# A change to a kernel

A Trainium2 kernel in raw Bass. Each change is traced through the code before it is run; then its result is given, and at the end why.

## The reference

~~~python
import numpy as np
import jax
import jax.numpy as jnp
def _softmax(x, axis=-1):
    return jax.nn.softmax(x, axis=axis)
def _gelu(x):
    return jax.nn.gelu(x, approximate=True)
def _silu(x):
    return jax.nn.silu(x)
def _sigmoid(x):
    return jax.nn.sigmoid(x)
def _layernorm(x, axis=-1, eps=1e-05):
    m = jnp.mean(x, axis=axis, keepdims=True)
    v = jnp.var(x, axis=axis, keepdims=True)
    return (x - m) / jnp.sqrt(v + eps)
def _scatter_add(tgt, idx, src, axis=0):
    return tgt.at[idx].add(src)
def _segment_sum(src, seg, n):
    return jax.ops.segment_sum(src, seg, n)
kernel_name = 'mk_adj_preln_d1_adj_r2_a7ce50'
def setup_inputs(seed: int=0):
    np.random.seed(seed)
    _w = jnp.asarray
    def _rec_inputs():
        import jax
        import jax.numpy as jnp
        _gk = jax.random.key(seed)
        x = -0.0005207 + 1.001 * jax.random.normal(jax.random.fold_in(_gk, 1), (8192, 128), jnp.float32)
        _w = (1.0 + jnp.arange(8192, dtype=jnp.float32)) ** (-0.5)
        _w = _w / _w.mean()
        _pij = jnp.clip(0.000488281 * _w[:, None] * _w[None, :], 0.0, 1.0)
        _a = jax.random.uniform(jax.random.fold_in(_gk, 2), (8192, 8192)) < _pij
        _a = jnp.logical_or(_a, jnp.eye(8192, dtype=bool))
        _af = _a.astype(jnp.float32)
        _af = _af * jax.random.uniform(jax.random.fold_in(_gk, 3), (8192, 8192), jnp.float32, 0.05, 1)
        adj = _af
        return (x, adj)
    x, adj = _rec_inputs()
    def _L0_gnn_setup():
        import jax, jax.numpy as jnp
        import numpy as np
        N = 4096
        D_IN = 128
        D_OUT = 128
        key = jax.random.key(seed)
        k1, k2, k3 = jax.random.split(key, 3)
        x = jax.random.normal(k1, (N, D_IN), dtype=jnp.float32)
        adj = jax.random.uniform(k2, (N, N), dtype=jnp.float32)
        W = jax.random.normal(k3, (D_OUT, D_IN), dtype=jnp.float32) * (1.0 / np.sqrt(D_IN))
        return {'x': x, 'adj': adj, 'W': W}
    _L0_gnn_all = _L0_gnn_setup()
    _L0_gnn_in = {k: v for k, v in _L0_gnn_all.items() if k in ('W',)}
    del _L0_gnn_all
    return {'x': x, 'adj': adj, 'L0_gnn_W': _L0_gnn_in['W']}
def reference(x, adj, L0_gnn_W):
    import jax
    import jax.numpy as jnp
    def _L0_gnn_ref(x, adj, W):
        import jax, jax.numpy as jnp
        import numpy as np
        N = 4096
        D_IN = 128
        D_OUT = 128
        A_hat = adj + jnp.eye(adj.shape[0], dtype=adj.dtype)
        d_inv_sqrt = jnp.sum(A_hat, axis=1) ** (-0.5)
        A_norm = d_inv_sqrt[:, None] * A_hat * d_inv_sqrt[None, :]
        support = x @ W.T
        out = A_norm @ support
        return jax.nn.relu(out)
    h = jnp.maximum(_layernorm(x, axis=-1), 0.0)
    x = x + _L0_gnn_ref(h, adj, L0_gnn_W)
    return x
_drawn_inputs = setup_inputs
def setup_inputs(seed=0):
    import zlib
    import numpy as np
    out = dict(_drawn_inputs(seed))
    spreads = {}
    factors = {}
    for name, (base, spread) in spreads.items():
        noise = np.random.default_rng([zlib.crc32(name.encode()), seed]).standard_normal(out[name].shape)
        drawn = base * np.exp(spread * noise) if base else spread * noise
        out[name] = jnp.asarray(drawn.astype(out[name].dtype))
    for name, factor in factors.items():
        out[name] = (out[name] * factor).astype(out[name].dtype)
    return out
~~~

## The kernel

This version passes the check below.

~~~python
import concourse.bass as bass
from concourse import mybir
from contextlib import ExitStack
F32 = mybir.dt.float32
BF16 = mybir.dt.bfloat16
ALU = mybir.AluOpType
ACT = mybir.ActivationFunctionType
AXX = mybir.AxisListType.X
P = 128
Q = 32
NQ = P // Q
SUB = 4
B = P * SUB
M = B // Q
RUN = 4
BAND = 3
RAW = 5
POOL = 14
NACC = 6
EARLY = False
BACKLOG = 20
HELP = 3
US_PER_MB = {1: 4.9, 2: 3.9, 3: 3.5, 4: 3.3}
US_LAND = 2.5
US_BLOCK = 3.45
US_FOLD, US_MIX, US_DEGREE, US_SCALE = 0.9, 0.9, 0.4, 2.4
US_MIX_LAG = 4.0
class Run:
    def __init__(self, strip, first, width, kept, summed):
        self.strip, self.first, self.width, self.kept, self.summed = strip, first, width, kept, summed
        self.columns = range(first, first + width)
        self.homes = None
        self.number = None
class Plan:
    def __init__(self, G):
        self.G = G
        last_kept = [min(g + BAND, G - 1) for g in range(G)]
        lower, band, far, again = [], [], [], []
        for g in range(G):
            split = g // RUN * RUN
            lower.append([Run(g, a, RUN, True, True) for a in range(0, split, RUN)])
            band.append([Run(g, a, min(RUN, last_kept[g] + 1 - a), True, True)
                         for a in range(split, last_kept[g] + 1, RUN)])
            beyond = range(last_kept[g] + 1, G, RUN)
            far.append([Run(g, a, min(RUN, G - a), False, True) for a in beyond])
            again.append([Run(g, a, min(RUN, G - a), True, False) for a in beyond])
        self.near_runs = [len(lower[g]) + len(band[g]) for g in range(G)]
        self.far_runs = [len(far[g]) for g in range(G)]
        for g in range(G):
            for k, r in enumerate(lower[g] + band[g]):
                r.number = k
            for k, r in enumerate(far[g]):
                r.number = k
        self.has_again = [bool(again[g]) for g in range(G)]
        again = [r for g in range(G) for r in again[g]]
        rows_left = [G] * G
        sums_left = [NQ * (len(lower[g]) + len(band[g]) + len(far[g])) for g in range(G)]
        self.loads = []
        self.blocks = []
        self.sessions = []
        events = []
        ready = [None] * G
        raw_busy = [None] * RAW
        raw_free_at = [0.0] * RAW
        pool_owner = [None] * POOL
        flight, to_turn, to_sum, waiting, units, later = [], [], [], [], [], []
        act_jobs, dve_jobs, pe_jobs = [], [], []
        holder = {}
        bank_free = [(0.0, b, None) for b in range(NACC)]
        parked = set()
        t, step = 10.0, 0.1
        dma = t
        act = dve = pe = 0.0
        run, part, g = None, 0, 0
        started = -1
        finish_at = fetched_at = 0.0
        stored_at = []
        def put(at, *what):
            events.append((at, len(events), what))
        def known(r):
            return all(ready[b] is not None for b in r.columns)
        def done(n, what, at):
            later.append((at, "raw", (n, what)))
            i = self.loads[n][0].strip
            if what == "sum":
                sums_left[i] -= 1
                if not sums_left[i]:
                    dve_jobs.append((at, US_FOLD, "fold", i))
        def end_session(i, at):
            s = holder.pop(i)
            if not rows_left[i]:
                s["how"] = "gather"
                dve_jobs.append((at, 0.7, "gather", s["no"]))
            elif i in parked:
                s["how"] = "merge"
                dve_jobs.append((at, 0.7, "merge", s["no"]))
            else:
                s["how"] = "park"
                parked.add(i)
                act_jobs.append((at, 0.6, "park", s["no"]))
        def pick(jobs):
            for k, job in enumerate(jobs):
                if job[0] <= t:
                    return jobs.pop(k)
            return None
        while len(self.blocks) < G * G or dve_jobs or act_jobs or pe_jobs or holder:
            t += step
            assert t < 4000
            for x in [x for x in later if x[0] <= t]:
                later.remove(x)
                if x[1] == "home":
                    pool_owner[x[2]] = None
                else:
                    n, what = x[2]
                    raw_busy[n % RAW].discard(what)
                    if not raw_busy[n % RAW]:
                        raw_busy[n % RAW] = None
                        raw_free_at[n % RAW] = t
            for x in [x for x in flight if x[0] <= t]:
                flight.remove(x)
                n = x[1]
                if self.loads[n][0].kept:
                    to_turn.append(n)
                    if self.loads[n][0].strip in self.loads[n][0].columns:
                        put(t, "eye", n)
                if self.loads[n][0].summed:
                    to_sum.append([n, SUB])
            if dma <= t and raw_busy[len(self.loads) % RAW] is None:
                if run is None:
                    while g < G and not (lower[g] or band[g] or far[g]):
                        g += 1
                    if g < G and g > started:
                        started = g
                        put(t, "x", g)
                        dve_jobs.append((t + 12, 2.2, "normalise", g))
                        dma += 1.2
                    near = {id(r): r for r in [self.loads[n][0] for n in to_turn] + [self.loads[x[1]][0] for x in flight]
                            if r.kept and known(r)}
                    backlog = SUB * (len(units) + sum(r.width for r in near.values()))
                    free = [(lower[h], r) for h in range(g, G if EARLY else min(g + 1, G)) for r in lower[h] if known(r)]
                    if EARLY or g == G:
                        free += [(again, r) for r in again if known(r)]
                    chosen = None
                    if free and (backlog < BACKLOG or g == G or not (far[g] or band[g])):
                        chosen = free[0]
                    elif g < G and far[g]:
                        chosen = (far[g], far[g][0])
                    elif g < G and band[g]:
                        chosen = (band[g], band[g][0])
                    if chosen:
                        chosen[0].remove(chosen[1])
                        run, part = chosen[1], 0
                if run is not None:
                    n = len(self.loads)
                    fetched_at = max(fetched_at, raw_free_at[n % RAW])
                    put(fetched_at, "fetch", n)
                    dma = max(dma, t - step) + US_PER_MB[run.width] * run.width / 4
                    raw_busy[n % RAW] = {k for k, on in (("turn", run.kept), ("sum", run.summed)) if on}
                    self.loads.append((run, part))
                    flight.append((dma + US_LAND, n))
                    part += 1
                    if part == NQ:
                        run = None
            if dve <= t:
                job = pick(dve_jobs)
                n = to_turn[0] if to_turn else None
                r = self.loads[n][0] if to_turn else None
                if r is not None and r.homes is None:
                    spare = [k for k in range(POOL) if pool_owner[k] is None]
                    if len(spare) >= r.width:
                        fits = [k for k in spare if all(k + c in spare for c in range(r.width))]
                        r.homes = [fits[0] + c for c in range(r.width)] if fits else spare[:r.width]
                        for k in r.homes:
                            pool_owner[k] = r
                if job:
                    _, took, what, arg = job
                    put(t, what, arg)
                    dve = max(dve, t - step) + took
                    if what == "fold":
                        pe_jobs.append((dve + US_MIX_LAG, US_MIX, "mix", arg))
                    elif what == "degree":
                        put(dve + 0.2, "scale", arg)
                        ready[arg] = dve + US_SCALE + 0.2
                    elif what == "normalise":
                        put(dve, "spread", arg)
                        act_jobs.append((dve + 1.5, 2.0, "hidden", arg))
                    else:
                        s = self.sessions[arg]
                        bank_free.append((dve, s["bank"], s))
                        if what == "gather":
                            pe_jobs.append((max(dve + 0.2, finish_at), 2.2, "project", s["row"]))
                            finish_at = max(dve + 0.2, finish_at) + 5.0
                elif r is not None and r.homes is not None:
                    put(t, "turn", n)
                    dve = max(dve, t - step) + 0.17 + r.width * B / 960
                    to_turn.pop(0)
                    done(n, "turn", dve)
                    if self.loads[n][1] == NQ - 1:
                        waiting += [(r, c, dve) for c in r.columns]
                elif len(to_sum) > HELP:
                    n = to_sum.pop(1)[0]
                    put(t, "sum", n, None)
                    dve = max(dve, t - step) + 0.14 + self.loads[n][0].width * B / 960
                    done(n, "sum", dve)
            if act <= t:
                job = pick(act_jobs)
                if job:
                    _, took, what, arg = job
                    put(t, what, arg)
                    act = max(act, t - step) + took
                    if what == "park":
                        s = self.sessions[arg]
                        bank_free.append((act, s["bank"], s))
                    elif what == "finish":
                        put(max([t - 4.0] + [at + 0.01 for at in stored_at[-2:-1]]), "again_x", arg)
                        put(act, "add", arg)
                        stored_at.append(max([act + 4.0] + stored_at[-1:]))
                        put(stored_at[-1], "store", arg)
                elif to_sum:
                    x = to_sum[0]
                    n = x[0]
                    put(t, "sum", n, SUB - x[1])
                    act = max(act, t - step) + 0.22 + self.loads[n][0].width * P / 1200
                    x[1] -= 1
                    if not x[1]:
                        to_sum.pop(0)
                        done(n, "sum", act)
            units += [x for x in waiting if ready[x[1]] is not None and max(ready[x[1]], x[2]) <= t]
            waiting = [x for x in waiting if ready[x[1]] is None or max(ready[x[1]], x[2]) > t]
            if pe <= t:
                job = pick(pe_jobs)
                open_bank = [b for b in bank_free if b[0] <= t]
                able = [x for x in units if x[0].strip in holder] if not open_bank else units
                if job:
                    _, took, what, arg = job
                    put(t, what, arg)
                    pe = max(pe, t - step) + took
                    if what == "mix":
                        dve_jobs.append((pe + 0.2, US_DEGREE, "degree", arg))
                    else:
                        act_jobs.append((pe + 0.2, 1.9, "finish", arg))
                elif able:
                    x = able[0]
                    units.remove(x)
                    r, c = x[:2]
                    i = r.strip
                    if i not in holder:
                        open_bank.sort(key=lambda b: b[0])
                        bank_free.remove(open_bank[0])
                        s = dict(no=len(self.sessions), row=i, bank=open_bank[0][1], former=open_bank[0][2],
                                 begin=len(self.blocks))
                        self.sessions.append(s)
                        holder[i] = s
                    s = holder[i]
                    s["end"] = len(self.blocks)
                    put(t, "block", len(self.blocks))
                    home = r.homes[c - r.first]
                    self.blocks.append((r, c, s, home))
                    pe = max(pe, t - step) + US_BLOCK
                    later.append((pe, "home", home))
                    rows_left[i] -= 1
                    if not rows_left[i]:
                        end_session(i, pe + 0.2)
            for i in list(holder):
                idle = not any(x[0].strip == i for x in units)
                soon = any(x[0].strip == i for x in waiting)
                if len(holder) == NACC and idle and not soon and not any(b[0] <= t + 4 for b in bank_free):
                    end_session(i, max(t, pe) + 0.2)
                elif idle and not soon and rows_left[i] and self.done_with(i, g, again, rows_left[i]):
                    end_session(i, max(t, pe) + 0.2)
        self.timeline = [what for _, _, what in sorted(events)]
        self.us = t
    def done_with(self, i, g, again, left):
        return not EARLY and left == sum(r.width for r in again if r.strip == i) and g < self.G
def gcn_kernel(nc, x, adj, w, out):
    N, D = x.shape
    G = N // B
    EPS = 1e-5
    plan = Plan(G)
    loads, blocks, timeline = plan.loads, plan.blocks, plan.timeline
    assert Q * SUB == P == D and G * B == N and NQ == SUB
    x_v = x.rearrange("(q g t c) d -> g q c t d", q=NQ, t=SUB, c=Q)
    out_v = out.rearrange("(q g t c) d -> g q c t d", q=NQ, t=SUB, c=Q)
    adj_v = adj.rearrange("(a g u r) (q e) -> g a q r u e", a=NQ, g=G, u=SUB, r=Q, q=NQ)
    ctx = ExitStack()
    with ctx:
        def sb(name, shape, dt=F32):
            return ctx.enter_context(nc.sbuf_tensor(name, shape, dt))
        def pb(name):
            return ctx.enter_context(nc.psum_tensor(name, [P, B], F32))
        def sem(name):
            return ctx.enter_context(nc.semaphore(name))
        KEEP = G if EARLY else 2
        parks = [e[1] for e in timeline if e[0] == "park"]
        merges = [e[1] for e in timeline if e[0] == "merge"]
        gathers = [e[1] for e in timeline if e[0] == "gather"]
        row_of = [s["row"] for s in plan.sessions]
        parked_rows = [row_of[k] for k in parks]
        raw = [sb(f"raw{k}", [P, SUB * RUN * P]) for k in range(RAW)]
        pool_t = sb("pool", [P, POOL * SUB, M, Q])
        S = sb("S", [P, G, SUB, D])
        parked = sb("parked", [P, len(parked_rows), B])
        near_sums = sb("near_sums", [P, KEEP, max(plan.near_runs), M])
        far_sums = sb("far_sums", [P, KEEP, NQ * max(plan.far_runs), SUB])
        near_sum = sb("near_sum", [P, M])
        far_sum = sb("far_sum", [P, SUB])
        same_row = sb("same_row", [P, Q])
        degree = sb("degree", [P, G, SUB])
        factor = sb("factor", [P, G, SUB])
        minus_half = sb("minus_half", [P, SUB])
        ident = sb("ident", [P, P])
        w_rows = sb("w_rows", [P, D])
        wT = sb("wT", [P, P])
        xg = sb("xg", [P, SUB, D])
        total = sb("total", [P, B])
        x_out = (xg, sb("x_out", [P, SUB, D]))
        fin = sb("fin", [P, SUB, D])
        stats = sb("stats", [P, SUB, 6])
        moments = sb("moments", [P, SUB, 2])
        variance = sb("variance", [P, SUB])
        minus_mean = sb("minus_mean", [P, SUB])
        rstd = sb("rstd", [P, SUB])
        shift = sb("shift", [P, SUB])
        junk = sb("junk", [P, 2, RUN * P], BF16)
        acc = [pb(f"acc{r}") for r in range(NACC)]
        aux = pb("aux")
        fold = pb("fold")
        raw_in = [sem(f"raw_in{k}") for k in range(RAW)]
        w_in = sem("w_in")
        x_in = sem("x_in")
        x_out_in = [sem(f"x_out_in{r}") for r in range(2)]
        stored = [sem(f"stored{r}") for r in range(2)]
        ident_ready = sem("ident_ready")
        consts_ready = sem("consts_ready")
        wT_made = sem("wT_made")
        wT_ready = sem("wT_ready")
        eye_added = sem("eye_added")
        turned = sem("turned")
        multiplied = sem("multiplied")
        act_summed = sem("act_summed")
        dve_summed = sem("dve_summed")
        parked_ready = sem("parked_ready")
        merged_ready = sem("merged_ready")
        stats_ready = sem("stats_ready")
        moments_ready = sem("moments_ready")
        var_ready = sem("var_ready")
        rstd_ready = sem("rstd_ready")
        shift_ready = sem("shift_ready")
        h_ready = sem("h_ready")
        same_row_ready = sem("same_row_ready")
        near_sum_ready = sem("near_sum_ready")
        folded = sem("folded")
        degree_ready = sem("degree_ready")
        factor_ready = sem("factor_ready")
        s_ready = sem("s_ready")
        total_ready = sem("total_ready")
        projected = sem("projected")
        relu_ready = sem("relu_ready")
        fin_ready = sem("fin_ready")
        act_no, dve_no, turn_no, eye_no = {}, {}, {}, {}
        act_sums, dve_sums = 0, 0
        home_free = {}
        emptied = {}
        for e in timeline:
            if e[0] == "sum" and e[2] is None:
                dve_sums += 1
                dve_no[e[1]] = dve_sums
            elif e[0] == "sum":
                act_sums += 1
                act_no[e[1]] = act_sums
            elif e[0] == "turn":
                turn_no[e[1]] = len(turn_no) + 1
                run = loads[e[1]][0]
                if run not in home_free:
                    home_free[run] = max(emptied.get(k, 0) for k in run.homes)
            elif e[0] == "eye":
                eye_no[e[1]] = len(eye_no) + 1
            elif e[0] == "block":
                emptied[blocks[e[1]][3]] = e[1] + 1
        all_turned = {}
        for n, k in turn_no.items():
            all_turned[loads[n][0]] = max(k, all_turned.get(loads[n][0], 0))
        def raw_there(eng, n):
            eng.wait_ge(raw_in[n % RAW], 16 * NQ * (n // RAW + 1))
            if n in eye_no:
                eng.wait_ge(eye_added, eye_no[n])
        def raw_free(eng, n):
            m = n - RAW
            if m in act_no:
                eng.wait_ge(act_summed, act_no[m])
            if m in dve_no:
                eng.wait_ge(dve_summed, dve_no[m])
            if m in turn_no:
                eng.wait_ge(turned, turn_no[m])
        def load_quadrants(eng, n, quadrants):
            run, part = loads[n]
            first, past = run.first * P, (run.first + run.width) * P
            for q in quadrants:
                a, c = (part, q) if run.kept else (q, part)
                to = raw[n % RAW][Q * q:Q * (q + 1), 0:SUB * run.width * P].rearrange("r (u e) -> r u e", u=SUB)
                eng.dma_start(to, adj_v[run.strip, a, c][:, :, first:past]).then_inc(raw_in[n % RAW], 16)
        def rows_of(n):
            return raw[n % RAW][:, 0:SUB * loads[n][0].width * P].rearrange("p (u e) -> p u e", u=SUB)
        def by_node(rows):
            return rows.rearrange("f (q t c) -> f q t c", q=NQ, t=SUB)
        def nodes_in(eng, to, g, signal, quadrants):
            for q in quadrants:
                eng.dma_start(to[Q * q:Q * (q + 1)], x_v[g, q]).then_inc(signal, 16)
        def parked_there(eng, k):
            row = row_of[k]
            eng.wait_ge(parked_ready, parked_rows.index(row) + 1)
            earlier = [m for m in merges if row_of[m] == row and m < k]
            if earlier:
                eng.wait_ge(merged_ready, merges.index(earlier[-1]) + 1)
        block = ctx.enter_context(nc.Block())
        @block.sync
        def _(sp):
            sp.dma_start(w_rows[:], w[:, :]).then_inc(w_in, 16)
            fins = stores = 0
            for e in timeline:
                if e[0] == "fetch":
                    raw_free(sp, e[1])
                    load_quadrants(sp, e[1], (0, 1))
                elif e[0] == "x":
                    if e[1] >= 1:
                        sp.wait_ge(h_ready, e[1])
                    nodes_in(sp, xg, e[1], x_in, (0, 1))
                elif e[0] == "again_x":
                    if fins == 0:
                        sp.wait_ge(h_ready, G)
                    if fins >= 2:
                        sp.wait_ge(stored[fins % 2], 16 * NQ * (fins // 2))
                    nodes_in(sp, x_out[fins % 2], e[1], x_out_in[fins % 2], range(NQ))
                    fins += 1
                elif e[0] == "store":
                    sp.wait_ge(fin_ready, stores + 1)
                    for q in range(NQ):
                        sp.dma_start(out_v[e[1], q], x_out[stores % 2][Q * q:Q * (q + 1)]).then_inc(
                            stored[stores % 2], 16)
                    stores += 1
            for r in range(2):
                sp.wait_ge(stored[r], 16 * NQ * ((G + 1 - r) // 2))
        @block.gpsimd
        def _(pool):
            nc.gpsimd.memset(ident[:], 0.0).then_inc(consts_ready, 1)
            pool.wait_ge(consts_ready, 1)
            nc.gpsimd.affine_select(out=ident[:], in_=ident[:], compare_op=ALU.not_equal, fill=1.0, base=0,
                                    pattern=[[-1, P]], channel_multiplier=1).then_inc(ident_ready, 1)
            nc.gpsimd.memset(minus_half[:], -0.5).then_inc(consts_ready, 1)
            pool.wait_ge(ident_ready, 1)
            pool.wait_ge(consts_ready, 2)
            fins = 0
            for e in timeline:
                if e[0] == "eye":
                    n = e[1]
                    run, a = loads[n]
                    pool.wait_ge(raw_in[n % RAW], 16 * NQ * (n // RAW + 1))
                    width = run.width * P
                    at = (run.strip - run.first) * P
                    for u in range(SUB):
                        tile = raw[n % RAW][:, u * width + at + Q * u:u * width + at + Q * (u + 1)]
                        last = nc.gpsimd.tensor_tensor(out=tile, in0=tile, in1=ident[:, Q * a:Q * (a + 1)],
                                                       op=ALU.add)
                    last.then_inc(eye_added, 1)
                elif e[0] == "spread":
                    g = e[1]
                    pool.wait_ge(var_ready, g + 1)
                    if g >= 1:
                        pool.wait_ge(h_ready, g)
                    nc.gpsimd.tensor_tensor(out=rstd[:], in0=variance[:], in1=minus_half[:],
                                            op=ALU.pow).then_inc(rstd_ready, 1)
                    pool.wait_ge(rstd_ready, g + 1)
                    nc.gpsimd.tensor_tensor(out=shift[:], in0=minus_mean[:], in1=rstd[:],
                                            op=ALU.mult).then_inc(shift_ready, 1)
                elif e[0] == "scale":
                    g = e[1]
                    pool.wait_ge(degree_ready, g + 1)
                    nc.gpsimd.tensor_tensor(out=factor[:, g, :], in0=degree[:, g, :], in1=minus_half[:],
                                            op=ALU.pow).then_inc(factor_ready, 1)
                    pool.wait_ge(factor_ready, g + 1)
                    pool.wait_ge(h_ready, g + 1)
                    nc.gpsimd.tensor_tensor(out=S[:, g], in0=S[:, g],
                                            in1=factor[:, g, :].unsqueeze(2).broadcast_to([P, SUB, D]),
                                            op=ALU.mult).then_inc(s_ready, 1)
                elif e[0] == "add":
                    pool.wait_ge(relu_ready, fins + 1)
                    pool.wait_ge(x_out_in[fins % 2], 16 * NQ * (fins // 2 + 1))
                    nc.gpsimd.tensor_tensor(out=x_out[fins % 2][:], in0=fin[:], in1=x_out[fins % 2][:],
                                            op=ALU.add).then_inc(fin_ready, 1)
                    fins += 1
        @block.scalar
        def _(act):
            act.wait_ge(wT_made, 1)
            nc.scalar.copy(wT[:], aux[:, 0:P]).then_inc(wT_ready, 1)
            sums = fins = 0
            for e in timeline:
                if e[0] == "fetch":
                    raw_free(act, e[1])
                    load_quadrants(act, e[1], (2, 3))
                elif e[0] == "x":
                    if e[1] >= 1:
                        act.wait_ge(h_ready, e[1])
                    nodes_in(act, xg, e[1], x_in, (2, 3))
                elif e[0] == "sum" and e[2] is not None:
                    n, u = e[1:]
                    run, part = loads[n]
                    raw_there(act, n)
                    if run.strip >= KEEP:
                        act.wait_ge(degree_ready, run.strip - KEEP + 1)
                    sums += 1
                    if sums > 2:
                        act.wait_ge(act_summed, sums - 2)
                    if run.kept:
                        to = near_sums[:, run.strip % KEEP, run.number, SUB * part + u:SUB * part + u + 1]
                    else:
                        to = far_sums[:, run.strip % KEEP, NQ * run.number + part, u:u + 1]
                    nc.scalar.activation(junk[:, sums % 2, 0:run.width * P], rows_of(n)[:, u], ACT.Copy,
                                         accum_out=to).then_inc(act_summed, 1)
                elif e[0] == "park":
                    s = plan.sessions[e[1]]
                    act.wait_ge(multiplied, s["end"] + 1)
                    nc.scalar.copy(parked[:, parked_rows.index(s["row"]), :],
                                   acc[s["bank"]][:]).then_inc(parked_ready, 1)
                elif e[0] == "hidden":
                    g = e[1]
                    act.wait_ge(shift_ready, g + 1)
                    for s in range(SUB):
                        last = nc.scalar.activation(S[:, g, s, :], xg[:, s, :], ACT.Relu, bias=shift[:, s:s + 1],
                                                    scale=rstd[:, s:s + 1])
                    last.then_inc(h_ready, 1)
                elif e[0] == "finish":
                    i = e[1]
                    act.wait_ge(projected, fins + 1)
                    if fins >= 1:
                        act.wait_ge(fin_ready, fins)
                    for s in range(SUB):
                        last = nc.scalar.activation(fin[:, s, :], aux[:, s * D:(s + 1) * D], ACT.Relu,
                                                    scale=factor[:, i, s:s + 1])
                    last.then_inc(relu_ready, 1)
                    fins += 1
        @block.vector
        def _(dve):
            dve.wait_ge(ident_ready, 1)
            nc.vector.tensor_reduce(same_row[:], ident[:].rearrange("p (q c) -> p c q", q=NQ), AXX,
                                    ALU.add).then_inc(same_row_ready, 1)
            fins = 0
            for e in timeline:
                if e[0] == "turn":
                    n = e[1]
                    run, a = loads[n]
                    raw_there(dve, n)
                    if home_free[run]:
                        dve.wait_ge(multiplied, home_free[run])
                    k = 0
                    while k < run.width:
                        past = k + 1
                        while past < run.width and run.homes[past] == run.homes[past - 1] + 1:
                            past += 1
                        of = rows_of(n)[:, :, k * P:past * P].rearrange("p u (t c) -> p t u c", c=Q)
                        to = pool_t[:, SUB * run.homes[k]:SUB * (run.homes[past - 1] + 1), SUB * a:SUB * (a + 1), :]
                        last = nc.vector.transpose(to, of)
                        k = past
                    last.then_inc(turned, 1)
                elif e[0] == "sum" and e[2] is None:
                    n = e[1]
                    run, part = loads[n]
                    raw_there(dve, n)
                    if run.kept:
                        to = near_sums[:, run.strip % KEEP, run.number, SUB * part:SUB * (part + 1)]
                    else:
                        to = far_sums[:, run.strip % KEEP, NQ * run.number + part, :]
                    nc.vector.tensor_reduce(to, rows_of(n), AXX, ALU.add).then_inc(dve_summed, 1)
                elif e[0] == "normalise":
                    g = e[1]
                    dve.wait_ge(x_in, 16 * NQ * (g + 1))
                    if g >= 1:
                        dve.wait_ge(h_ready, g)
                    for s in range(SUB):
                        last = nc.vector.bn_stats(stats[:, s, :], xg[:, s, :])
                    last.then_inc(stats_ready, 1)
                    dve.wait_ge(stats_ready, g + 1)
                    for s in range(SUB):
                        last = nc.vector.bn_aggr(moments[:, s, :], stats[:, s, :])
                    last.then_inc(moments_ready, 1)
                    dve.wait_ge(moments_ready, g + 1)
                    nc.vector.tensor_scalar(minus_mean[:], moments[:, :, 0], -1.0, None, ALU.mult)
                    nc.vector.tensor_scalar(variance[:], moments[:, :, 1], EPS, None, ALU.add).then_inc(var_ready, 1)
                elif e[0] == "fold":
                    g = e[1]
                    mine = [n for n in range(len(loads)) if loads[n][0].strip == g and loads[n][0].summed]
                    dve.wait_ge(act_summed, max(act_no.get(n, 0) for n in mine))
                    if any(n in dve_no for n in mine):
                        dve.wait_ge(dve_summed, max(dve_no.get(n, 0) for n in mine))
                    if g >= 1:
                        dve.wait_ge(folded, g)
                    if plan.far_runs[g]:
                        nc.vector.tensor_reduce(far_sum[:], far_sums[:, g % KEEP, 0:NQ * plan.far_runs[g], :].rearrange(
                            "p k u -> p u k"), AXX, ALU.add)
                    nc.vector.tensor_reduce(near_sum[:], near_sums[:, g % KEEP, 0:plan.near_runs[g], :].rearrange(
                        "p k m -> p m k"), AXX, ALU.add).then_inc(near_sum_ready, 1)
                elif e[0] == "degree":
                    g = e[1]
                    dve.wait_ge(folded, g + 1)
                    if plan.far_runs[g]:
                        nc.vector.tensor_tensor(out=degree[:, g, :], in0=fold[:, 0:SUB], in1=far_sum[:],
                                                op=ALU.add).then_inc(degree_ready, 1)
                    else:
                        nc.vector.tensor_copy(degree[:, g, :], fold[:, 0:SUB]).then_inc(degree_ready, 1)
                elif e[0] == "merge":
                    s = plan.sessions[e[1]]
                    dve.wait_ge(multiplied, s["end"] + 1)
                    parked_there(dve, e[1])
                    home = parked[:, parked_rows.index(s["row"]), :]
                    nc.vector.tensor_tensor(out=home, in0=acc[s["bank"]][:], in1=home,
                                            op=ALU.add).then_inc(merged_ready, 1)
                elif e[0] == "gather":
                    s = plan.sessions[e[1]]
                    nodes = total[:].rearrange("f (t q c) -> f q t c", q=NQ, t=SUB)
                    if fins >= 1:
                        dve.wait_ge(projected, fins)
                    dve.wait_ge(multiplied, s["end"] + 1)
                    if s["row"] in parked_rows:
                        parked_there(dve, e[1])
                        nc.vector.tensor_tensor(out=nodes, in0=by_node(acc[s["bank"]][:]),
                                                in1=by_node(parked[:, parked_rows.index(s["row"]), :]),
                                                op=ALU.add).then_inc(total_ready, 1)
                    else:
                        nc.vector.tensor_copy(nodes, by_node(acc[s["bank"]][:])).then_inc(total_ready, 1)
                    fins += 1
        @block.tensor
        def _(pe):
            pe.wait_ge(w_in, 16)
            pe.wait_ge(ident_ready, 1)
            nc.tensor.transpose(aux[:, 0:P], w_rows[:], ident[:]).then_inc(wT_made, 1)
            fins = 0
            for e in timeline:
                if e[0] == "block":
                    k = e[1]
                    run, j, s, home = blocks[k]
                    if k == s["begin"] and s["former"]:
                        former = s["former"]
                        if former["how"] == "park":
                            pe.wait_ge(parked_ready, parks.index(former["no"]) + 1)
                        elif former["how"] == "merge":
                            pe.wait_ge(merged_ready, merges.index(former["no"]) + 1)
                        else:
                            pe.wait_ge(total_ready, gathers.index(former["no"]) + 1)
                    pe.wait_ge(s_ready, j + 1)
                    pe.wait_ge(turned, all_turned[run])
                    for t in range(SUB):
                        last = nc.tensor.matmul(acc[s["bank"]][:], S[:, j, t, :],
                                                pool_t[:, SUB * home + t].rearrange("p m r -> p (m r)"),
                                                start=k == s["begin"] and t == 0, stop=k == s["end"] and t == SUB - 1)
                    last.then_inc(multiplied, 1)
                elif e[0] == "mix":
                    g = e[1]
                    pe.wait_ge(near_sum_ready, g + 1)
                    pe.wait_ge(same_row_ready, 1)
                    for q in range(NQ):
                        last = nc.tensor.matmul(fold[Q * q:Q * (q + 1), 0:SUB], same_row[:],
                                                near_sum[:, SUB * q:SUB * (q + 1)], start=True, stop=True)
                    last.then_inc(folded, 1)
                elif e[0] == "project":
                    pe.wait_ge(total_ready, fins + 1)
                    if fins == 0:
                        pe.wait_ge(wT_ready, 1)
                    else:
                        pe.wait_ge(relu_ready, fins)
                    for s in range(SUB):
                        last = nc.tensor.matmul(aux[:, s * D:(s + 1) * D], total[:, s * P:(s + 1) * P], wT[:],
                                                start=True, stop=True)
                    last.then_inc(projected, 1)
                    fins += 1
def kernel(x, adj, L0_gnn_W):
    import numpy as np
    import concourse.bacc as bacc
    from concourse.bass_utils import run_bass_kernel_spmd
    nc = bacc.Bacc("TRN2", target_bir_lowering=False, num_devices=1, dynamic_dma_scratch_size=1024)
    arrays = {"x": np.ascontiguousarray(x), "adj": np.ascontiguousarray(adj), "w": np.ascontiguousarray(L0_gnn_W)}
    aps = [nc.dram_tensor(n, a.shape, mybir.dt.from_np(a.dtype), kind="ExternalInput").ap() for n, a in arrays.items()]
    out = nc.dram_tensor("out", arrays["x"].shape, F32, kind="ExternalOutput").ap()
    gcn_kernel(nc, *aps, out)
    return run_bass_kernel_spmd(nc, [arrays], core_ids=[0]).results[0]["out"]
~~~

## The check

Each version is built for the chip and then run in the instruction-level simulator with its race detector on. The run must end, and the outputs must be finite and agree with the reference within bounds. A version can fail by a data race, a semaphore race, a deadlock, NaN or inf, wrong values, a read of memory that it has not written, or a refusal by the build. The simulator fills memory that was never written with NaN and refuses most reads of bytes that still belong to an earlier tile. The race detector takes semaphore waits and drains, with what follows from them, as order. Queue order serves between TensorE's matmuls and transposes, except in the row-tile case below; on another engine it does not order a compute instruction's write after an earlier compute instruction's read, whatever the distance. It also counts as data races, when nothing orders them, two engines on one PSUM bank and 32-partition quadrant, reads included; two matmuls from different row tiles of one tiling mode into one bank and quadrant; and two Pool instructions in which different Q7 cores both read or both write the same 16 partitions, the cores being counted from each operand's start partition. A wait on an engine's compute instruction covers its earlier compute instructions. Most reads of SBUF or PSUM bytes last written under another tensor's name are refused, padding included.

## Change 1, to the kernel above

~~~diff
--- before.py
+++ after.py
@@ -2,7 +2,6 @@
 from concourse import mybir
 from contextlib import ExitStack
 F32 = mybir.dt.float32
-BF16 = mybir.dt.bfloat16
 ALU = mybir.AluOpType
 ACT = mybir.ActivationFunctionType
 AXX = mybir.AxisListType.X
@@ -15,10 +14,10 @@
 RUN = 4
 BAND = 3
 RAW = 5
-POOL = 14
+POOL = 13
 NACC = 6
-EARLY = False
-BACKLOG = 20
+EARLY = True
+BACKLOG = 32
 HELP = 3
 US_PER_MB = {1: 4.9, 2: 3.9, 3: 3.5, 4: 3.3}
 US_LAND = 2.5
@@ -301,7 +300,7 @@
         S = sb("S", [P, G, SUB, D])
         parked = sb("parked", [P, len(parked_rows), B])
         near_sums = sb("near_sums", [P, KEEP, max(plan.near_runs), M])
-        far_sums = sb("far_sums", [P, KEEP, NQ * max(plan.far_runs), SUB])
+        far_sums = sb("far_sums", [P, 2, NQ * max(plan.far_runs), SUB])
         near_sum = sb("near_sum", [P, M])
         far_sum = sb("far_sum", [P, SUB])
         same_row = sb("same_row", [P, Q])
@@ -309,19 +308,19 @@
         factor = sb("factor", [P, G, SUB])
         minus_half = sb("minus_half", [P, SUB])
         ident = sb("ident", [P, P])
-        w_rows = sb("w_rows", [P, D])
         wT = sb("wT", [P, P])
         xg = sb("xg", [P, SUB, D])
         total = sb("total", [P, B])
         x_out = (xg, sb("x_out", [P, SUB, D]))
         fin = sb("fin", [P, SUB, D])
+        w_rows = fin[:, 0, :]
         stats = sb("stats", [P, SUB, 6])
         moments = sb("moments", [P, SUB, 2])
         variance = sb("variance", [P, SUB])
         minus_mean = sb("minus_mean", [P, SUB])
         rstd = sb("rstd", [P, SUB])
         shift = sb("shift", [P, SUB])
-        junk = sb("junk", [P, 2, RUN * P], BF16)
+        junk = (total, fin[:].rearrange("p t d -> p (t d)"))
         acc = [pb(f"acc{r}") for r in range(NACC)]
         aux = pb("aux")
         fold = pb("fold")
@@ -415,7 +414,7 @@
         block = ctx.enter_context(nc.Block())
         @block.sync
         def _(sp):
-            sp.dma_start(w_rows[:], w[:, :]).then_inc(w_in, 16)
+            sp.dma_start(w_rows, w[:, :]).then_inc(w_in, 16)
             fins = stores = 0
             for e in timeline:
                 if e[0] == "fetch":
@@ -505,16 +504,16 @@
                     n, u = e[1:]
                     run, part = loads[n]
                     raw_there(act, n)
-                    if run.strip >= KEEP:
-                        act.wait_ge(degree_ready, run.strip - KEEP + 1)
+                    if run.strip >= (KEEP if run.kept else 2):
+                        act.wait_ge(degree_ready, run.strip - (KEEP if run.kept else 2) + 1)
                     sums += 1
                     if sums > 2:
                         act.wait_ge(act_summed, sums - 2)
                     if run.kept:
                         to = near_sums[:, run.strip % KEEP, run.number, SUB * part + u:SUB * part + u + 1]
                     else:
-                        to = far_sums[:, run.strip % KEEP, NQ * run.number + part, u:u + 1]
-                    nc.scalar.activation(junk[:, sums % 2, 0:run.width * P], rows_of(n)[:, u], ACT.Copy,
+                        to = far_sums[:, run.strip % 2, NQ * run.number + part, u:u + 1]
+                    nc.scalar.activation(junk[sums % 2][:, 0:run.width * P], rows_of(n)[:, u], ACT.Copy,
                                          accum_out=to).then_inc(act_summed, 1)
                 elif e[0] == "park":
                     s = plan.sessions[e[1]]
@@ -568,7 +567,7 @@
                     if run.kept:
                         to = near_sums[:, run.strip % KEEP, run.number, SUB * part:SUB * (part + 1)]
                     else:
-                        to = far_sums[:, run.strip % KEEP, NQ * run.number + part, :]
+                        to = far_sums[:, run.strip % 2, NQ * run.number + part, :]
                     nc.vector.tensor_reduce(to, rows_of(n), AXX, ALU.add).then_inc(dve_summed, 1)
                 elif e[0] == "normalise":
                     g = e[1]
@@ -594,7 +593,7 @@
                     if g >= 1:
                         dve.wait_ge(folded, g)
                     if plan.far_runs[g]:
-                        nc.vector.tensor_reduce(far_sum[:], far_sums[:, g % KEEP, 0:NQ * plan.far_runs[g], :].rearrange(
+                        nc.vector.tensor_reduce(far_sum[:], far_sums[:, g % 2, 0:NQ * plan.far_runs[g], :].rearrange(
                             "p k u -> p u k"), AXX, ALU.add)
                     nc.vector.tensor_reduce(near_sum[:], near_sums[:, g % KEEP, 0:plan.near_runs[g], :].rearrange(
                         "p k m -> p m k"), AXX, ALU.add).then_inc(near_sum_ready, 1)
@@ -631,7 +630,7 @@
         def _(pe):
             pe.wait_ge(w_in, 16)
             pe.wait_ge(ident_ready, 1)
-            nc.tensor.transpose(aux[:, 0:P], w_rows[:], ident[:]).then_inc(wT_made, 1)
+            nc.tensor.transpose(aux[:, 0:P], w_rows, ident[:]).then_inc(wT_made, 1)
             fins = 0
             for e in timeline:
                 if e[0] == "block":
~~~

### Trace

1. Hunks in order.
- `BF16` is dropped.
- `POOL` goes 14→13, `EARLY` True, `BACKLOG` 32. The plan is reordered, and `KEEP` becomes G = 16.
- `far_sums` keeps 2 slots. `near_sums` gets 16.
- `w_rows` becomes `fin[:, 0, :]`.
- `junk` becomes `(total, fin flat)` in fp32.
- The w DMA and the transpose take the AP directly.
- ACT's sum wait splits: near uses KEEP, far uses 2.
- Far writes and the far fold index `% 2`.

2. Names and shapes. `BF16` was used only by `junk`, so nothing dangles. `junk[sums % 2][:, 0:run.width * P]` slices `total` [128,512] or the flat view of `fin` [128,512]; width 4 gives 512 columns, exactly in bounds. An fp32 SBUF output is legal for ScalarE. `w_rows` is [128,128] fp32, as before.

3. Space, in bytes per partition. raw 5·8192 = 40960; pool 13·4·512·4 = 106496; S 32768. The largest near_runs is 4 (g = 15: lower 0, 4, 8 and band 12), so near_sums is 16·4·16·4 = 4096. far_sums is 2·12·4·4 = 384. near_sum, far_sum, same_row, degree, factor and minus_half total 736. ident and wT take 1024; xg, total, x_out and fin 8192; statistics 192. The sum is 194848 plus 2048 per parked row. With all 16 rows parked it is 227616; 224 KiB less the kernel's 1024 scratch is 228352. Even that case fits, by about 600 bytes, leaving little room for padding. With 15 rows it is 225568.

4. Is w safe in `fin`? The w DMA writes it, PE waits `w_in` and reads it, and `wT_made` rises. ACT's first instruction waits `wT_made` ≥ 1, and its first sum (sums = 1) goes to `junk[1]` = fin. Write, read, overwrite are chained by semaphores.

5. Can successive dummy outputs race? Sum 3 writes fin again after `act_summed` ≥ 1, sum 4 writes total after ≥ 2. Each buffer's previous writer is covered.

6. Can an ACT sum overlap a gather or projection on `total`? A gather occurs when `rows_left[i]` is 0, so row i has its block with column 15. That block needs `ready[15]`, set by degree 15, after fold 15. DVE executes fold 15 itself, waiting `act_summed` for the largest ACT number of strip 15. Is that the last ACT sum of all? g reaches 15 only with lower, band and far of strips up to 14 loaded; `free` considers h ≥ g, and `again` runs are not summed. So the last summed loads belong to strip 15. DVE takes index 1 only when more than three are queued, never the last, so ACT performs the final sum and its number is strip 15's. The same DVE queue issues the gather after that wait: no ACT write to total remains.

7. Same question for `fin`. `finish` waits `projected`, which follows `total_ready`, which follows step 6. The dummy writes are complete. Pool's add reads fin after `relu_ready`, and no sum comes later to overwrite it.

8. near_sums with early lower runs: strip 15 may be summed while g = 5. Slot `15 % 16` is its own, and `run.strip >= 16` is never true, so neither a wait nor a reuse exists. Each fold reads exactly 0:near_runs, all written by its own loads.

9. far_sums with two slots: only `lower` and `again` can be early; `far` is chosen for the current g. Strip 2 reuses slot 0; ACT waits `degree_ready` ≥ 1, whose degree comes after fold 0's read. Strip 11 waits ≥ 10, i.e. degree 9. DVE's own far sums have no such wait. For them, degree(g-2) contains a `folded` wait, and `folded` follows `near_sum_ready`, later on DVE than the far reduce. That orders the read before the new write if degree g-2 precedes in the timeline. Between them strip g-1 loads at least 12 quarters: strip 10 has far width 2 and bands 4 and 2, about 28 µs, against roughly 14 µs from last sum to degree. It holds.

10. Could fold g precede degree g-1 on DVE, so mix g overwrites `fold`? Tightest are strips 13 to 15, each possibly with only its 4 band loads if the lower ones went early. Four loads cost 3.3 µs each, plus 1.2 for x: 14.4 µs. Fold to degree is 0.9 + 4.0 + up to 3.45 + 0.9 + 0.2, plus up to 2.3 µs of DVE occupancy at each end, about 14 at worst and about 8 typically. This is narrow at the extreme; jobs have priority on DVE and PE. Normally degree g-1 precedes, and `near_sum_ready` then covers its PSUM read. `far_sum` is no longer used after strip 11, which has at least 12 loads, so turn completions and fetch waits order its reuse.

11. Can the planner starve with 13 homes? Worst is g % 4 = 3: unready columns held by strips g-1, g-2, g-3 are 3 + 2 + 1 = 6, and strip g needs 4 + 3. The total is 13, exactly enough. Ready columns are drained by PE, and early lower runs are taken only when `known`, so their homes empty too. `spare[:r.width]` accepts scattered homes, and the turn loop splits them.

12. Banks: six holders. `done_with` returns False under EARLY, but the `len(holder) == NACC` branch ends an idle session without waiting columns. Bands keep at most about four rows "soon", so an idle one can be released. Several merges per row then occur: `parked_there` waits the park and the last earlier merge of that row, and bank reuse waits by `how`. The chains close for park, merge and gather.

13. Home reuse: `home_free` takes the largest `emptied` over the run's homes in timeline order, and DVE waits `multiplied` for it. `again_x` still waits `h_ready` G before touching `xg`, and every `x` event is earlier since g has passed 15.

14. Weighing: no certain fault is found. The riskiest new access is ACT's dummy output in `total` against the gather, closed by fold 15's `dve.wait_ge(act_summed, ...)`. What remains is schedule-dependent: the exact pool fit, the late fold/degree spacing and a nearly full SBUF. The forecast is a pass.

Verdict before the run: it passes the check (chance of passing: 82 in 100).

### Result

The version deadlocked.

~~~text
DeadlockException: Deadlock detected!
simulate(): machine quiescent with 13 timeline(s) still parked — deadlock:
  Core 0: ACT waits for an instruction of its own.
  Core 0: ACT is stuck at I-7408 (DMACopy, kernel.py:407): h_ready (Sem127) is 14 and must be >= 15. ACT I-7422 (Activation, kernel.py:527) would add 1, but comes 9 instructions after this wait, on the same engine; 1 more instruction would add to it.
  Core 0: DVE is stuck at I-9201 (EventSemaphore, just before kernel.py:598): act_summed (Sem118) is 1146 and must be >= 1152. ACT I-7413 (Activation, kernel.py:516) would add 1, but comes 3 instructions after I-7408, where ACT is stuck; 21 more instructions would add to it.
  Core 0: PL is stuck at I-
~~~

## Trying a fix

ACT parks at a DMA of `nodes_in`: `h_ready` is 14 and must be 15, so this is `x` 15, and the raise comes from `hidden` 14, 9 instructions after that wait on ACT itself. DVE's wait for 1152 with `act_summed` at 1146 follows from it; the PL line is cut. `EARLY = True` loads lower runs ahead, so strip 14 can be left with its one band run: 1.2 + 4·3.3 = 14.4 µs from `x` 14 to `x` 15. `hidden` 14 is placed no sooner than 12 + 2.2 + 1.5 = 15.7 µs after `x` 14. Nothing in `Plan` orders the two. The planner must not pass strip g before `hidden` g is placed. Holding `g` keeps `x` ahead of its strip's band and far loads, and spares a second `xg`, for which SBUF has little room. Strips 12 and 13 have the same short band, so the gate covers every strip.

~~~diff
--- before.py
+++ after.py
@@ -73,4 +73,5 @@
         run, part, g = None, 0, 0
         started = -1
+        hidden = 0
         finish_at = fetched_at = 0.0
         stored_at = []
@@ -127,5 +128,5 @@
             if dma <= t and raw_busy[len(self.loads) % RAW] is None:
                 if run is None:
-                    while g < G and not (lower[g] or band[g] or far[g]):
+                    while g < G and hidden > g and not (lower[g] or band[g] or far[g]):
                         g += 1
                     if g < G and g > started:
@@ -211,4 +212,6 @@
                         s = self.sessions[arg]
                         bank_free.append((act, s["bank"], s))
+                    elif what == "hidden":
+                        hidden += 1
                     elif what == "finish":
                         put(max([t - 4.0] + [at + 0.01 for at in stored_at[-2:-1]]), "again_x", arg)
~~~

`x` g+1 is now placed in a later planner step than `hidden` g, so ACT's wait always looks back. While `g` is held, known lower and `again` runs may still load, and their homes drain. Wider strip spacing also eases the fold and degree order. The new order could change parked rows, of which even 16 fit by count, or the fit of 13 homes. A race behind the deadlock remains possible, but a pass is more likely. Chance of passing: 79 in 100.

The patched version passed the check.

The run confirms that the order in the plan was the fault; the patched version was not run on a chip. The patch cures it, but its gate is wider than the cause: while `g` is held it also keeps back the next strip's band and far loads, though only the `x` event has to follow `hidden` g. "No sooner than" 15.7 µs is false: `max(dve, t - step)` allows 15.6, still above 14.4.

## Why change 1 failed

A queue cannot pass a wait whose increment it issues itself later. The rule comes from the code and the message; the ScalarE queue is strict FIFO by the Trainium skill's PSUM page, so a chip would hang too.

Before the change `EARLY = False` protected these lines: strip 14's three lower runs and its band, 16 loads, about 53 µs, came between the two x events.

The trace in hindsight. No step compared `x` g+1 with `hidden` g. Step 13 quoted the `h_ready` wait only for `again_x`, and noted that `x` events precede it. The x wait, `act.wait_ge(h_ready, e[1])`, was never walked on ACT.

Step 10 had the deciding number, 14.4 µs, but set it only against fold to degree. The delays of the normalise and hidden jobs are printed in the same `Plan`. The assumption left unchecked was that a strip lasts longer than its normalisation, assured for strips 12, 13 and 14 only while they load their own lower runs.

Step 14's "no certain fault" fell with that. Step 9's count stands: strip 8, between strips 7 and 9, can be left with one far, one band and one lower run of width 4, which is 12 loads. They take 39.6 µs, more than the step's 14 µs, so its conclusion stands. Step 3's byte sum recounts correctly. The narrow fold/degree spacing of step 10 is not what the message reports; the patched version keeps those lines and passed.

To carry over. When a planner flag moves work out of a loop stage, recompute the shortest stage and compare it with every fixed delay between an event and the one that signals it. Then check, for each queue, that no wait is emitted ahead of an increment that it needs and that only the same queue issues.
